# A change to a kernel

A Trainium2 kernel in raw Bass. Each change is traced through the code before it is run; then its result is given, and at the end why.

## The inputs

From the reference program:

~~~python
kernel_name = 'mk_conv_seq_d4_conv_nhwc768_r4_d43897'
~~~

The reference program's inputs, by name, type and shape:

~~~text
x: float32 [4, 16, 16, 192]
L0_conv_norm1_scale: float32 [192]
L0_conv_norm1_bias: float32 [192]
L0_conv_qkv_w: float32 [192, 576]
L0_conv_qkv_b: float32 [576]
L0_conv_rel_pos_h: float32 [27, 16]
L0_conv_rel_pos_w: float32 [27, 16]
L0_conv_proj_w: float32 [192, 192]
L0_conv_proj_b: float32 [192]
L0_conv_norm2_scale: float32 [192]
L0_conv_norm2_bias: float32 [192]
L0_conv_fc1_w: float32 [192, 768]
L0_conv_fc1_b: float32 [768]
L0_conv_fc2_w: float32 [768, 192]
L0_conv_fc2_b: float32 [192]
L1_conv_w1: float32 [8, 24, 24, 2]
L1_conv_b1: float32 [8, 24, 2]
L1_conv_w2: float32 [8, 24, 24, 2]
L1_conv_b2: float32 [8, 24, 2]
L2_conv_ln1_w: float32 [192]
L2_conv_ln1_b: float32 [192]
L2_conv_qkv_w: float32 [192, 576]
L2_conv_qkv_b: float32 [576]
L2_conv_proj_w: float32 [192, 192]
L2_conv_proj_b: float32 [192]
L2_conv_rel_pos_h: float32 [27, 16]
L2_conv_rel_pos_w: float32 [27, 16]
L2_conv_ln2_w: float32 [192]
L2_conv_ln2_b: float32 [192]
L2_conv_fc1_w: float32 [192, 768]
L2_conv_fc1_b: float32 [768]
L2_conv_fc2_w: float32 [768, 192]
L2_conv_fc2_b: float32 [192]
L3_conv_w1: float32 [2, 8, 24, 24]
L3_conv_b1: float32 [2, 8, 24]
L3_conv_w2: float32 [2, 8, 24, 24]
L3_conv_b2: float32 [2, 8, 24]
~~~

## The kernel

This version passes the check below. Parts that the changes do not touch are left out, as marked.

~~~python
from contextlib import ExitStack
import numpy as np
import concourse.bass as bass
from concourse import mybir
F32 = mybir.dt.float32
ALU = mybir.AluOpType
ACT = mybir.ActivationFunctionType
AX = mybir.AxisListType.X
IMAGES, SIDE, CH = 4, 16, 192
WIN = 14
EDGE = SIDE - WIN
PLACES = SIDE * SIDE
TOKENS = IMAGES * PLACES
TILES = TOKENS // 128
HALF = CH // 2
REST = CH - 128
HEADS, HD = 12, 16
SLOTS = HEADS // 4
GROUP = 2 * HD
# ... lines 20 to 22 left out
MAIN_KEYS = WIN * WIN
RIGHT = IMAGES * WIN * EDGE
LOW = IMAGES * EDGE * SIDE
MAX_ROW, ONE_ROW = 2 * WIN, GROUP - 1
EDGE_QUERIES = (RIGHT, LOW)
CORNER_PADS = EDGE * (WIN - EDGE)
EDGE_KEYS = (RIGHT + WIN * (WIN - EDGE), LOW + CORNER_PADS + (WIN - EDGE) * WIN)
# ... lines 30 to 32 left out
MODES = SIDE * HALF_COLS
MCHUNK = MODES // 2
FULL = 128
LEFT = MODES - FULL
LEFT_AT = IMAGES * FULL
OUT_ORDER = (1, 3, 0, 2)
# ... lines 39 to 44 stand in the diff
def _keys(places, n):
    out = np.zeros((GROUP, n), np.float32)
    out[MAX_ROW] = 1.0
    for at in range(n):
        if at < len(places) and places[at] is not None:
            i, j = places[at]
            out[i, at] = out[WIN + j, at] = 4.0
# ... lines 52 to 54 left out
def _edge_places():
    right = [(b, r, w) for b in range(IMAGES) for r in range(WIN) for w in range(WIN, SIDE)]
    low = [(b, r, w) for b in range(IMAGES) for r in range(WIN, SIDE) for w in range(SIDE)]
# ... lines 58 to 63 left out
def _edge_codes():
    real, _ = _edge_places()
    asking, asked = np.zeros((2, 32, 2, 2, 128), np.float32), np.zeros((2, 32, 2, 2, CODED), np.float32)
    asking, asked = asking[0], asked[0]
    for kind in range(2):
        rows = HD * (1 - kind) + np.arange(2 * IMAGES)
# ... lines 70 to 77 left out
def _slot_columns():
    out = np.zeros((GROUP, 2 * SLOTS + 1), np.float32)
    for slot in range(SLOTS):
        rows = slice(HD, GROUP) if slot == 1 else slice(0, HD)
# ... lines 82 to 88 left out
    for b, rows in enumerate(left):
        for (part, k), (sign, src) in rows.items():
# ... lines 91 to 93 left out
def constants():
# ... lines 95 to 105 left out
    inverse = _by_modes(np.fft.irfft2(spec, s=(SIDE, SIDE), norm="ortho").reshape(2, MODES, PLACES),
# ... lines 107 to 130 left out
PROJ = [("c", chunk, part, "dve" if chunk else "act") for part in range(2) for chunk in range(CHUNKS)]
# ... lines 132 to 139 left out
    return sum(4 if p[0] in ("rel_h", "rel_w") else 1 for p in PROJ[:j + 1])
# ... lines 141 to 143 left out
GROUPS = [(slot, b) for slot in range(2) for b in range(IMAGES)]
GROUPS += [(slot, b) for slot in range(SLOTS) for b in (RIGHT_WIN, LOW_WIN)]
GROUPS += [(SLOTS - 1, b) for b in range(IMAGES)]
N_GROUPS = len(GROUPS)
AHEAD = 2
P_RING = 2
M_RING = 3
OUT_AT = {b: GROUPS.index((SLOTS - 1, b)) + 1 for b in range(IMAGES)}
EDGES = [n for n, (_, b) in enumerate(GROUPS) if b >= IMAGES]
def queries(b):
    return MAIN_KEYS if b < IMAGES else EDGE_QUERIES[b - IMAGES]
def key_tiles(b):
    return 2 if b < IMAGES else 3
def parts(b):
    return 2 if b < IMAGES else 1
PIECES = [(n, part) for n, (_, b) in enumerate(GROUPS) for part in range(parts(b))]
FIRST_PIECES = PIECES.index((AHEAD, 0)) + 1
def piece_bank(i):
# ... lines 162 to 167 stand in the diff
def edge_ready(n):
    return R_EDGES + 2 * n + 2
def out_bank(b):
    return b if b < 2 else 4 + b
def weighed_in(n):
    return 7 if n == N_GROUPS - 1 else 4
def sums_turned(n):
    return 3 * n + 1
def inverted(n):
    return 3 * n + 2
def inverses_turned(n):
# ... lines 179 to 184 stand in the diff
    pass
def build(nc, t, out):
    ctx = ExitStack()
    with ctx:
        def sb(name, shape):
            return ctx.enter_context(nc.sbuf_tensor(name, shape, F32))
        def sem(name):
            return ctx.enter_context(nc.semaphore(name))
        m = Named()
        m.banks = ctx.enter_context(nc.psum_tensor("banks", [128, 8, 512], F32))
        m.bank = [m.banks[:, i] for i in range(8)]
        m.x = sb("x_tok", [128, IMAGES, 2, CH])
        m.xb = sb("x_plus_bias", [128, IMAGES, 2, CH])
# ... lines 198 to 204 stand in the diff
        m.stats = sb("stats", [128, TILES, 6])
        m.meanvar = sb("meanvar", [128, TILES, 2])
        m.var, m.std, m.rstd = (sb(n, [128, TILES]) for n in ("var_eps", "std", "rstd"))
        m.negmax = sb("negmax", [128, 2, 32])
        m.negmaxT = sb("negmaxT", [128, M_RING, 32])
        m.o = sb("o_and_sums", [128, 2, 7 * 32])
        m.turned = sb("o_turned", [128, 2, 7 * 32])
        m.recip = sb("recip", [128, 2, 7])
# ... lines 213 to 218 stand in the diff
            n = int(np.prod(dims))
            view = base[0:rows, at:at + n]
            names = "abcde"[:len(dims)]
            if len(dims) > 1:
                view = view.rearrange(f"p ({' '.join(names)}) -> p {' '.join(names)}",
                                      **{k: d for k, d in zip(names, dims)})
            return view, at + n
# ... lines 226 to 232 stand in the diff
        m.xf, at = carve(arena, 0, HALF, 2, 2, IMAGES * MODES)
        m.o2, at = carve(arena, at, 128, 2, IMAGES, CH)
        m.o2_left, at = carve(arena, at, 128, CH)
        m.clip1, at = carve(arena, at, 128, 2, 2 * CH)
        m.o1, at = carve(arena, at, HALF + 1, 2, 2, IMAGES * MODES)
        m.mix, at = carve(arena, 0, 128, 4, 2, CH)
        m.ef, at = carve(arena, at, 128, 2, 2, CH)
        m.hpart, at = carve(arena, at, 128, 2, 2 * CH)
        m.z, at = carve(arena, at, HALF, 2, 2, IMAGES, MODES)
        m.an, at = carve(arena, at, HALF, 2, IMAGES * MODES)
        m.ak, at = carve(arena, at, HALF, 2, IMAGES * MODES)
        qflat = att
        m.o1n, at = carve(qflat, 0, HALF, 2, 2, IMAGES * MODES)
        m.o2k, at = carve(qflat, at, HALF, 2, IMAGES * MODES)
        m.s, at = carve(qflat, at, HALF, 2, IMAGES * MODES)
        m.clip3, at = carve(qflat, at, HALF, 2, IMAGES * MODES)
        m.hs, at = carve(qflat, at, HALF, 2, IMAGES * MODES)
        m.hef, at = carve(qflat, at, HALF, 2, 2, MODES)
        m.gb, at = carve(qflat, at, 128, 2, IMAGES, CH)
        m.gb_left, at = carve(qflat, at, 128, CH)
# ... lines 253 to 269 left out
        x_loaded = [sem(f"x_loaded{b}") for b in range(IMAGES)]
        ident_loaded = sem("ident_loaded")
        att_loaded, edges_loaded = sem("att_loaded"), sem("edges_loaded")
        spectral_loaded = sem("spectral_loaded")
        spare_set, ones_set, v_ones_set = sem("spare_set"), sem("ones_set"), sem("v_ones_set")
        o1_ones_set = sem("o1_ones_set")
        space_back_loaded = sem("space_back_loaded")
        weights_mixed = sem("weights_mixed")
        stored = sem("stored")
        def stage(name, takers="act dve"):
            s = Named()
            s.pe = sem(f"{name}_pe")
            s.act = sem(f"{name}_act") if "act" in takers else None
            s.dve = sem(f"{name}_dve") if "dve" in takers else None
            return s
        def attention_sems(l):
            s = Named()
            s.loaded = {n: sem(f"{n}{l}_loaded") for n in ("vecs", "qkv", "rel", "rows", "late")}
# ... lines 288 to 290 left out
            for k in range(2):
                n = stage(f"ln{l}_{k}")
                n.stats, n.mean, n.var, n.std, n.rstd, n.done = (sem(f"ln{l}_{k}_{q}") for q in ("stats", "mean", "var", "std", "rstd", "done"))
                s.ln.append(n)
# ... lines 295 to 303 stand in the diff
        S1.fwd, S1.mlp1 = stage("s1_fwd"), stage("s1_mlp1")
        S1.mlp2, S1.inv = stage("s1_mlp2", "dve"), stage("s1_inv", "dve")
        S1.clipped = sem("s1_clipped")
        S3 = Named()
# ... lines 308 to 310 left out
        S3.mixed, S3.ef, S3.s, S3.clipped = sem("s3_mixed"), sem("s3_ef"), sem("s3_s"), sem("s3_clipped")
        S3.shrunk, S3.hef, S3.hs = sem("s3_shrunk"), sem("s3_hef"), sem("s3_hs")
        def raster(ap):
            return ap.rearrange("k (b r w) -> k b r w", b=IMAGES, r=SIDE)
        def inner(ap):
            return raster(ap)[:, :, 0:WIN, 0:WIN]
        def window(ap, e):
            return raster(ap)[:, :, 0:WIN, WIN:SIDE] if e == 0 else raster(ap)[:, :, WIN:SIDE, :]
        def as_window(ap, e):
            n = EDGE_QUERIES[e]
            return ap[:, 0:n].rearrange("k (b r w) -> k b r w", b=IMAGES, r=WIN if e == 0 else EDGE)
        def by_columns(ap):
            return ap.rearrange("k (b w r) -> k b w r", b=2, r=SIDE)
        def row(j):
            return slice(GROUP * j, GROUP * (j + 1))
        def queries_of(slot, b, j):
            if b < IMAGES:
                return inner(m.q[row(j), slot])[:, b], inner(m.r[row(j), slot])[:, b]
            n, e = queries(b), b - IMAGES
            return m.edgeQ[row(j), slot, e, 0:n], m.edgeR[row(j), slot, e, 0:n]
        def keys_of(slot, b, j, tile):
            if b < IMAGES:
                at = PLACES * b + 128 * tile
                return m.k[row(j), slot // 2, at:at + 128], c["keys"][row(j), 128 * tile:128 * (tile + 1)]
            at, e = slice(128 * tile, 128 * (tile + 1)), b - IMAGES
# ... lines 336 to 342 stand in the diff
        S1_MLP2 = (0, 1, IMAGES, 2, 3)
        S1_MLP2_BANK = (0, 1, 2, 3, 2)
        def split(ap, b):
            return ap[..., FULL * b:FULL * (b + 1)], ap[..., LEFT_AT + LEFT * b:LEFT_AT + LEFT * (b + 1)]
        block = ctx.enter_context(nc.Block())
        @block.sync
        def _(sp):
# ... lines 350 to 355 left out
            sp.dma_start(c["slot_cols"][:], t["slot_cols"]).then_inc(ident_loaded, 16)
# ... lines 357 to 374 left out
            for l in range(2):
# ... lines 376 to 395 left out
                for j in range(4):
                    sp.dma_start(m.k[GROUP * j:GROUP * j + HD, 1], m.k[GROUP * j + HD:GROUP * (j + 1), 1]).then_inc(s.k_moved, 16)
                sp.wait_ge(s.edge_inputs, R_EDGES)
                for n, (slot, b) in enumerate(GROUPS):
                    sp.wait_ge(s.maxT, n + 1)
                    for block in range(4):
                        lo, src = 32 * block, m.negmaxT[:, n % M_RING, :]
                        if b >= IMAGES:
                            dst, src = m.edgeR[MAX_ROW::GROUP, slot, b - IMAGES, lo:lo + 32], src[lo:lo + 4]
                        else:
                            dst = m.r[MAX_ROW::GROUP, slot, PLACES * b:PLACES * (b + 1)].rearrange("j (a q) -> j a q", a=2)[:, :, lo:lo + 32]
                            src = src[lo:lo + 8]
                            if block == 3:
                                dst, src = dst[:, 0], src[::2]
                        sp.dma_start(dst, src).then_inc(s.max_rows[n % M_RING], 16)
            out_dram = out.rearrange("b h w c -> b (h w) c").rearrange("b (t p) c -> b p t c", p=128)
            for n, b in enumerate(OUT_ORDER):
                sp.wait_ge(S3.inv.dve, n + 1)
                sp.dma_start(out_dram[b], m.xb[:, b]).then_inc(stored, 16)
# ... lines 415 to 422 stand in the diff
                pool.wait_ge(s.ln[0].dve, 2)
                for half in range(2):
                    for e in range(2):
                        pool.tensor_copy(as_window(m.yEdge[:, half, e], e), window(m.yT[:, half], e)).then_inc(s.edge_inputs, 1)
                pool.wait_ge(s.proj_in.dve, taken_out(job("rel_h", SIDE // 2 - 1, 0))[1])
                for slot in range(SLOTS):
                    pool.tensor_copy(as_window(m.edgeR[:, slot, 0], 0), window(m.r[:, slot], 0)).then_inc(s.edge_inputs, 1)
                pool.wait_ge(s.loaded["vecs"], 16 * 2)
                pool.wait_ge(ident_loaded, 16 * 2)
                pool.wait_ge(edges_loaded, 16 * 3)
                def edge(n):
                    slot, b = GROUPS[EDGES[n]]
                    e = b - IMAGES
                    real, kind = EDGE_QUERIES[e], slot % 2
                    if e == 1:
                        pool.tensor_copy(as_window(m.edgeR[:, slot, 1], 1), window(m.r[:, slot], 1))
                    pool.tensor_tensor(as_window(m.edgeQ[:, slot, e], e), window(m.q[:, slot], e), as_window(c["query_codes"][:, kind, e], e), ALU.add)
                    if slot == 2:
                        pool.wait_ge(s.k_moved, 16 * 4)
                    pool.tensor_scalar(as_window(m.edgeK[:, slot, e], e), window(m.k[:, slot // 2], e),
                                       c["slot_cols"][:, SLOTS + slot:SLOTS + slot + 1], None, ALU.mult).then_inc(s.edge_inputs, 1)
                    bias = wl["vecs"][:, 13 + slot:14 + slot]
                    pool.tensor_scalar(m.edgeK[:, slot, e, real:CODED], c["key_codes"][:, kind, e, real:CODED], bias, None, ALU.add)
                    pool.tensor_copy(m.edgeK[:, slot, e, CODED:], bias.broadcast_to([128, 3 * 128 - CODED]))
                    pool.wait_ge(s.edge_inputs, edge_masked(n))
                    pool.tensor_tensor(m.edgeK[:, slot, e, 0:real], m.edgeK[:, slot, e, 0:real], c["key_codes"][:, kind, e, 0:real], ALU.add)\
                        .then_inc(s.edge_inputs, 1)
                def divide(n):
# ... lines 451 to 461 stand in the diff
                    divide(n)
                    if n + 2 < len(EDGES):
                        edge(n + 2)
                    elif n + 2 < len(EDGES) + IMAGES:
# ... lines 466 to 468 left out
                        pool.tensor_tensor(m.xb[:, b], m.x[:, b], wl["rows"][:, 0:1].broadcast_to([128, 2, CH]), ALU.add)\
                            .then_inc(s.bias_added, 1)
                pool.wait_ge(s.fc1.act, HID_TILES)
                for b in range(IMAGES):
                    pool.wait_ge(s.out_proj.dve, b + 1)
                    pool.tensor_tensor(m.xb[:, b], m.x[:, b], wl["rows"][:, 1:2].broadcast_to([128, 2, CH]), ALU.add)\
# ... lines 475 to 477 left out
            pool.tensor_scalar(f1.w1[:, 2], f1.w1[:, 1], -1.0, None, ALU.mult).then_inc(weights_mixed, 1)
            pool.tensor_scalar(f1.w2[0:HALF, 2], f1.w2[0:HALF, 1], -1.0, None, ALU.mult).then_inc(weights_mixed, 1)
            pool.tensor_copy(f1.w2[0:HALF, 3], f1.w2[0:HALF, 0]).then_inc(weights_mixed, 1)
            pool.tensor_tensor(f3.mixw[:, :, 0], f3.w[:, :, 0], f3.w[:, :, 1], ALU.add).then_inc(weights_mixed, 1)
            pool.tensor_tensor(f3.mixw[:, :, 1], f3.w[:, :, 0], f3.w[:, :, 1], ALU.subtract).then_inc(weights_mixed, 1)
            pool.wait_ge(weights_mixed, 5)
            pool.tensor_scalar(f3.mixw[:], f3.mixw[:], 0.5, None, ALU.mult).then_inc(weights_mixed, 1)
            attention(1, lambda eng, b: eng.wait_ge(S1.inv.dve, b + 1))
        @block.tensor
        def _(pe):
            mm = nc.tensor.matmul
# ... lines 489 to 492 left out
                        last = nc.tensor.transpose(m.bank[bank0 + 2 * g + half][:, 128 * i:128 * (i + 1)],
                                                   m.xn[:, 4 * g + i, REST * half:REST * half + 128], c["ident"][:])
                        if i == 3:
                            last.then_inc(ln.pe, 1)
# ... lines 497 to 506 stand in the diff
            def open_bank(s, j):
                if j >= 8:
                    wait_for(pe, s.proj_in, *taken_out(j - 8))
                return m.bank[job_bank(j)]
            def project(l, first, last):
                s, wl = A[l], w[l]
                for short in (False, True):
                    for j in range(first, last):
                        kind, g, part, _ = PROJ[j]
                        bank = m.bank[job_bank(j)] if short else open_bank(s, j)
                        rows = rest_rows(j) if short else slice(0, 128)
                        if kind == "c":
                            if not short and g == 0:
                                if part == 1:
                                    turn_norm(s.ln[0], 0, 1)
                                pe.wait_ge(s.ln[0].act, part + 1)
                                pe.wait_ge(s.ln[0].dve, part + 1)
                            half = (j + short) % 2
                            ins = mm(bank[:, :], wl["qkv"][rows, half, 128 * g:128 * (g + 1)], m.yT[rows, half, 512 * part:512 * (part + 1)],
                                     start=not short, stop=short)
                        elif kind == "v_edge":
# ... lines 528 to 530 left out
                            ins = mm(bank[0:n, 0:CH], m.yEdge[rows, half, g, 0:n], wl["qkv"][rows, half, 2 * CH:3 * CH],
                                     start=not short, stop=short)
                        if short:
                            ins.then_inc(s.proj_in.pe, 1)
            def project_values(l):
                s, wl = A[l], w[l]
# ... lines 537 to 543 left out
                for pair in range(first, first + IMAGES, 2):
                    for tile in range(2):
                        for j in (pair, pair + 1):
                            rows, at = rest_rows(j), 128 * (2 * (j - first) + tile)
                            ins = mm(m.bank[job_bank(j)][:, CH * tile:CH * (tile + 1)], m.yT[rows, 1 - j % 2, at:at + 128],
                                     wl["qkv"][rows, 1 - j % 2, 2 * CH:3 * CH], start=False, stop=True, skip_group_check=True)
                            if tile == 1:
                                ins.then_inc(s.proj_in.pe, 1)
            def relate(l, j):
                s, wl = A[l], w[l]
                kind, g, _, _ = PROJ[j]
# ... lines 555 to 559 left out
                for n in range(2):
                    at = 2 * g + n
                    for quad in range(4):
                        q = (m.q if kind == "rel_h" else m.qw)[row(quad)].rearrange("k s (b r w) -> k s b r w", b=IMAGES, r=SIDE)
                        ins = mm(bank[row(quad), 192 * n:192 * (n + 1)], wl["rel"][row(quad), 0 if kind == "rel_h" else 1, at % WIN],
                                 q[:, :, :, at], start=True, stop=True)
                        if n == 1:
                            ins.then_inc(s.proj_in.pe, 1)
            def score(l, i):
                s = A[l]
                n, part = PIECES[i]
                slot, b = GROUPS[n]
                bank0 = piece_bank(i)
                if i == 0:
                    wait_for(pe, s.proj_in, *taken_out(job("rel_h", SIDE // 2 - 1, 0)))
                    wait_for(pe, s.proj_in, *taken_out(job("rel_w", SIDE // 2 - 1, 0)))
# ... lines 576 to 581 stand in the diff
                    pe.wait_ge(edges_loaded, 16 * 3)
                    pe.wait_ge(s.edge_inputs, edge_ready(EDGES.index(n)))
                for with_rel in (False, True):
                    for j in range(4):
                        if b < IMAGES:
                            at = PLACES * b + 128 * part
                            o = m.bank[bank0 + j][:, 0:MAIN_KEYS]
                            asking = (m.r if with_rel else m.q)[row(j), slot, at:at + 128]
                            if with_rel:
                                asked = c["keys"][row(j)].rearrange("k (r w) -> k r w", r=SIDE)[:, 0:WIN, 0:WIN]
                            else:
                                asked = inner(m.k[row(j), slot // 2])[:, b]
# ... lines 594 to 598 left out
                        ins = mm(o, asking, asked, start=not with_rel, stop=with_rel)
                        if with_rel:
                            ins.then_inc(s.scores, 1)
            def turn(l, n):
# ... lines 603 to 613 left out
                for tile in range(key_tiles(b)):
                    for with_rel in (False, True):
                        for j in range(4):
                            last = mm(m.bank[4 + j][:, cols * tile:cols * (tile + 1)], keys_of(slot, b, j, tile)[with_rel],
                                      queries_of(slot, b, j)[with_rel], start=not with_rel, stop=with_rel)
                            if with_rel and tile == key_tiles(b) - 1:
                                last.then_inc(s.turned, 1)
            def weigh(l, n):
                s = A[l]
                slot, b = GROUPS[n]
                pe.wait_ge(s.probs, min(4 * (n + 1) + 1, 4 * N_GROUPS))
                cols, tiles = queries(b), key_tiles(b)
# ... lines 626 to 631 left out
            def attention(l):
                s, wl = A[l], w[l]
                if l == 0:
                    pe.wait_ge(ones_set, 1)
                    for _ in range(WARM_UPS):
                        mm(m.bank[7][:, 0:2 * MAIN_KEYS], m.probsT[:, 0, 0, 0:128], m.probsT[:, 0, 0, :], start=True, stop=True)
# ... lines 638 to 643 left out
                for j in range(job("rel_w", 0, 0), len(PROJ)):
                    relate(l, j)
                for i in range(FIRST_PIECES):
                    score(l, i)
# ... lines 648 to 658 stand in the diff
                    if n + AHEAD < N_GROUPS:
                        score(l, PIECES.index((n + AHEAD, parts(GROUPS[n + AHEAD][1]) - 1)))
                    if n > 0:
                        weigh(l, n - 1)
                    if n + AHEAD + 1 < N_GROUPS and parts(GROUPS[n + AHEAD + 1][1]) == 2:
                        score(l, PIECES.index((n + AHEAD + 1, 0)))
                    for b in range(2):
                        if n == OUT_AT[b] + 1:
                            if b == 0:
                                pe.wait_ge(s.max, len(PIECES))
                            out_project(s, wl, b)
                weigh(l, N_GROUPS - 1)
                out_project(s, wl, 2)
                turn_norm(s.ln[1], 4, 0)
                def fc1(j, short):
# ... lines 674 to 682 left out
                    rows, half = rest_rows(j) if short else slice(0, 128), (j + short) % 2
                    ins = mm(m.bank[j % 8][:, :], wl["fc1"][rows, half, 128 * hid:128 * (hid + 1)], m.yT[rows, half, 512 * g:512 * (g + 1)],
                             start=not short, stop=short)
                    if short:
                        ins.then_inc(s.fc1.pe, 1)
                for first in range(0, 2 * HID_TILES, 4):
# ... lines 689 to 692 left out
                    if first == 0:
                        pe.wait_ge(s.pv_out, N_GROUPS)
# ... lines 695 to 705 left out
            def spectral1():
# ... lines 707 to 718 left out
                for j in range(8):
                    g, half, part = j // 4, j // 2 % 2, j % 2
# ... lines 721 to 748 left out
                def inverse(b):
                    pe.wait_ge(S1.mlp2.dve, 1 + max(S1_MLP2.index(b), S1_MLP2.index(IMAGES)))
                    for tile in range(2):
                        for n, (row, o2) in enumerate(((0, m.o2[:, 0, b]), (1, m.o2[:, 1, b]), (2 + b, m.o2_left[:, :]))):
                            last = mm(m.bank[4 + b][:, CH * tile:CH * (tile + 1)], c["inverse"][:, row, 128 * tile:128 * (tile + 1)], o2,
                                      start=n == 0, stop=n == 2)
# ... lines 755 to 763 left out
            def spectral3():
# ... lines 765 to 790 left out
                for j in range(8):
# ... lines 792 to 797 left out
                    lo = slice(HALF * half, HALF * (half + 1))
# ... lines 799 to 801 left out
                for half in range(2):
                    lo = slice(HALF * half, HALF * (half + 1))
# ... lines 804 to 851 left out
        def _(act):
            run = nc.scalar.activation
            def load_table(func, at=0):
                run(m.spare[:, at:at + 1], m.spare[:, 3:4], func)
            def root(ln, g):
                act.wait_ge(ln.var, g + 1)
                run(m.std[:, 4 * g:4 * g + 4], m.var[:, 4 * g:4 * g + 4], ACT.Sqrt).then_inc(ln.std, 1)
            def take_norm(wl, ln, bank0, col, g):
                act.wait_ge(ln.pe, 2 * g + 1)
                run(m.yT[:, 0, 512 * g:512 * (g + 1)], m.bank[bank0 + 2 * g][:, :], ACT.Identity,
                    scale=wl["vecs"][:, col:col + 1], bias=wl["vecs"][:, col + 2:col + 3]).then_inc(ln.act, 1)
            def attention(l):
                s, wl = A[l], w[l]
                load_table(ACT.Sqrt)
                for g in range(2):
                    root(s.ln[0], g)
                    act.wait_ge(s.loaded["vecs"], 16 * 2)
# ... lines 869 to 871 left out
                for j, (kind, g, part, who) in enumerate(PROJ):
# ... lines 873 to 876 left out
                    if kind == "c":
                        for slot in range(2):
                            cols = slice(512 * part, 512 * (part + 1))
                            by = c["slot_cols"][:, slot:slot + 1], m.q_bias[:, l, slot:slot + 1]
                            run(m.q[:, slot, cols], bank[:, :], ACT.Identity, scale=by[0], bias=by[1])
                            ins = run(by_columns(m.qw[:, slot, cols]), bank[:, :].rearrange("k (b r w) -> k b w r", b=2, r=SIDE), ACT.Identity,
                                      scale=by[0], bias=by[1])
                    elif kind == "rel_w":
# ... lines 885 to 899 stand in the diff
                    if n >= 2:
                        act.wait_ge(s.weighed, attended(n - 2))
                    run(m.o[:, n % 2, 0:cols], m.bank[weighed_in(n)][:, 0:cols], ACT.Copy).then_inc(s.pv_out, 1)
                for n, (slot, b) in enumerate(GROUPS):
                    act.wait_ge(s.turned, 4 * (n + 1))
                    if n >= P_RING:
                        act.wait_ge(s.pv, 4 * (n - P_RING + 1))
# ... lines 907 to 914 stand in the diff
                take_norm(wl, s.ln[1], 4, 9, 0)
                load_table(ACT.Gelu)
                for j in range(2 * HID_TILES):
                    g, hid = divmod(j, HID_TILES)
# ... lines 919 to 922 left out
                    if j == 4:
                        take_norm(wl, s.ln[1], 4, 9, 1)
                    act.wait_ge(s.fc1.pe, j + 1)
                    run(m.hidT[:, hid, 512 * g:512 * (g + 1)], m.bank[j % 8][:, :], ACT.Gelu, bias=wl["cols"][:, hid:hid + 1])\
                        .then_inc(s.fc1.act, 1)
            def spectral1():
                for j in range(0, 8, 2):
# ... lines 930 to 934 left out
                    run(left, src[:, :, FULL:MODES], ACT.Copy, scale=1.0 / SIDE).then_inc(S1.fwd.act, 1)
# ... lines 936 to 941 left out
            def spectral3():
# ... lines 943 to 946 left out
                for j in range(8):
# ... lines 948 to 951 left out
                    if mix == 3:
                        dst = m.hpart[0:HALF, half, 0:2 * MODES]
                        run(dst, m.bank[j % 4][0:HALF, 0:2 * MODES], ACT.Copy).then_inc(S3.fwd.act, 1)
# ... lines 955 to 957 left out
                for j in (0, 2):
                    act.wait_ge(S3.chan.pe, j + 1)
                    run(m.ak[:, j // 2, 0:2 * MODES], m.bank[4 + j][0:HALF, 0:2 * MODES], ACT.Copy).then_inc(S3.chan.act, 1)
# ... lines 961 to 971 left out
                for j, dst in jobs:
# ... lines 973 to 976 left out
                    run(dst, src, ACT.Copy).then_inc(S3.back.act, 1)
# ... lines 978 to 983 left out
        def _(dve):
# ... lines 985 to 987 left out
            def normalise(wl, ln, x_ready, eps, bank0, col, meanwhile=None, taken=0):
                def take_norm(g):
                    dve.wait_ge(ln.pe, 2 * g + 2)
                    dve.tensor_scalar(m.yT[:, 1, 512 * g:512 * (g + 1)], m.bank[bank0 + 2 * g + 1][:, :],
                                      wl["vecs"][:, col + 1:col + 2], wl["vecs"][:, col + 3:col + 4], ALU.mult, ALU.add).then_inc(ln.dve, 1)
                for g in range(2):
# ... lines 994 to 1003 left out
                    dve.tensor_scalar(m.var[:, 4 * g:4 * g + 4], m.meanvar[:, 4 * g:4 * g + 4, 1], eps, None, ALU.add).then_inc(ln.var, 1)
# ... lines 1005 to 1007 left out
                    dve.reciprocal(m.rstd[:, 4 * g:4 * g + 4], m.std[:, 4 * g:4 * g + 4]).then_inc(ln.rstd, 1)
                    dve.wait_ge(ln.rstd, g + 1)
                    for i in range(4 * g, 4 * g + 4):
                        dve.tensor_scalar(m.xn[:, i], m.x[:, i // 2, i % 2], m.meanvar[:, i, 0:1], m.rstd[:, i:i + 1],
                                          ALU.subtract, ALU.mult).then_inc(ln.done, 1)
                take_norm(1)
            def attention(l, x_ready, meanwhile=None):
                s, wl = A[l], w[l]
                def first_input(b):
                    x_ready(b)
                    if b == 2:
                        dve.wait_ge(s.loaded["vecs"], 16 * 2)
                        dve.wait_ge(ident_loaded, 16 * 2)
                        dve.tensor_tensor(m.q_bias[:, l], wl["vecs"][:, 4:7], c["slot_cols"][:, 0:SLOTS], ALU.mult).then_inc(s.bias_scaled, 1)
# ... lines 1022 to 1029 left out
                def take_job(j):
                    kind, g, part, who = PROJ[j]
                    dve.wait_ge(s.proj_in.pe, produced(j))
                    bank = m.bank[job_bank(j)]
                    if kind == "c":
                        cols = slice(512 * part, 512 * (part + 1))
                        if g == 2:
                            by = c["slot_cols"][:, 2:3], m.q_bias[:, l, 2:3]
                            dve.tensor_scalar(m.q[:, 2, cols], bank[:, :], *by, ALU.mult, ALU.add)
                            dve.tensor_scalar(by_columns(m.qw[:, 2, cols]), bank[:, :].rearrange("k (b r w) -> k b w r", b=2, r=SIDE), *by,
                                              ALU.mult, ALU.add)
                        ins = dve.tensor_scalar(m.k[:, g - 1, cols], bank[:, :], wl["vecs"][:, 6 + g:7 + g], None, ALU.add)
                    else:
# ... lines 1043 to 1045 left out
                        ins = dve.tensor_tensor(at, bank[:, 0:2 * 192].rearrange("k (r n w) -> k r n w", r=2, w=SIDE), at, ALU.add)
                    ins.then_inc(s.proj_in.dve, 1)
                def take_max(i):
                    n, part = PIECES[i]
# ... lines 1050 to 1056 stand in the diff
                        rows = slice(0, queries(b))
                        dve.tensor_reduce(at[rows, 0:4], m.banks[rows, bank0:bank0 + 4, 0:EDGE_KEYS[b - IMAGES]], AX, ALU.max, negate=True)\
                           .then_inc(s.max, 1)
                    if part < parts(b) - 1:
                        return
                    if n >= M_RING:
                        ring, landed = max_landed(n - M_RING)
                        dve.wait_ge(s.max_rows[ring], landed)
# ... lines 1065 to 1070 stand in the diff
                    dve.wait_ge(s.pv_out, n + 1)
                    if l == 0 and n == 0:
# ... lines 1073 to 1079 stand in the diff
                    dve.transpose(m.inverse[:, ring].rearrange("k (n c) -> k n c", c=GROUP),
                                  m.recip[:, ring].unsqueeze(2).broadcast_to([128, 7, GROUP])).then_inc(s.inverted, 1)
                for j, (kind, g, part, who) in enumerate(PROJ):
                    if who == "dve":
                        take_job(j)
                for i in range(FIRST_PIECES):
                    take_max(i)
                dve.wait_ge(s.out_proj.pe, 1)
                dve.wait_ge(s.loaded["rows"], 16)
                dve.tensor_tensor(wl["rows"][:, 0], m.bank[7][:, 0:CH], wl["rows"][:, 0], ALU.add).then_inc(s.bias_scaled, 1)
                for n in range(N_GROUPS):
                    if n + AHEAD < N_GROUPS:
# ... lines 1092 to 1106 left out
            def spectral1():
                dve.memset(m.o1[HALF:HALF + 1, :, 0], 1.0).then_inc(o1_ones_set, 1)
                for j in range(1, 8, 2):
# ... lines 1110 to 1114 left out
                    dve.tensor_scalar(left, src[:, :, FULL:MODES], 1.0 / SIDE, None, ALU.mult).then_inc(S1.fwd.dve, 1)
                for j in range(1, 8, 2):
# ... lines 1117 to 1119 left out
                    dve.tensor_scalar(m.o1[0:HALF, half, 1, cols], m.bank[4 + j % 4][0:HALF, 0:cols.stop - cols.start],
                                      f1.b1[:, 1, half:half + 1], 0.0, ALU.add, ALU.max).then_inc(S1.mlp1.dve, 1)
# ... lines 1122 to 1140 left out
            def unmix(dst, g, h, stage_sem):
# ... lines 1142 to 1144 left out
                dve.tensor_tensor(dst(1, 3), g[1], h[0], ALU.add).then_inc(stage_sem, 1)
            def spectral3():
                dve.wait_ge(A[1].fc2.dve, IMAGES)
                dve.tensor_tensor(m.mix[:, 2:4], m.x[:, 0:2], m.x[:, 2:4], ALU.subtract).then_inc(S3.mixed, 1)
                dve.tensor_tensor(m.ef[:], m.x[:, 0:2], m.x[:, 2:4], ALU.add).then_inc(S3.ef, 1)
                dve.wait_ge(S3.ef, 1)
                dve.tensor_tensor(m.mix[:, 0], m.ef[:, 0], m.ef[:, 1], ALU.add).then_inc(S3.mixed, 1)
# ... lines 1152 to 1165 left out
                for j in range(1, 8, 2):
                    half, g = j // 4, j // 2 % 2
                    dve.wait_ge(S3.mlp1.pe, j + 1)
                    dve.tensor_scalar(m.o1n[0:HALF, half, 1, 2 * MODES * g:2 * MODES * (g + 1)], m.bank[j % 4][0:HALF, 0:2 * MODES],
                                      f3.b[:, 0, 1, half:half + 1], 0.0, ALU.add, ALU.max).then_inc(S3.mlp1.dve, 1)
                sv = m.s.rearrange("k d (b n) -> k d b n", b=IMAGES)
                for half in range(2):
                    for g in range(2):
                        cols = slice(2 * MODES * g, 2 * MODES * (g + 1))
                        dve.wait_ge(S3.o2nk.pe, 2 * half + g + 1)
                        dve.scalar_tensor_tensor(m.s[:, half, cols], m.bank[2 * half + g][0:HALF, 0:2 * MODES], f3.b[:, 1, 1, half:half + 1],
                                                 m.o2k[:, half, cols], ALU.add, ALU.add).then_inc(S3.s, 1)
# ... lines 1178 to 1184 left out
                    for dst, n in ((full, slice(0, FULL)), (left, slice(FULL, MODES))):
                        dve.tensor_tensor(dst[:, 2:4], sv[:, half, 0:2, n], sv[:, half, 2:4, n], ALU.subtract).then_inc(S3.hs, 1)
                    dve.tensor_tensor(m.hef[:, half], sv[:, half, 0:2], sv[:, half, 2:4], ALU.add).then_inc(S3.hef, 1)
                    dve.wait_ge(S3.hef, half + 1)
                    for dst, n in ((full, slice(0, FULL)), (left, slice(FULL, MODES))):
                        dve.tensor_tensor(dst[:, 0], m.hef[:, half, 0, n], m.hef[:, half, 1, n], ALU.add).then_inc(S3.hs, 1)
                        dve.tensor_tensor(dst[:, 1], m.hef[:, half, 0, n], m.hef[:, half, 1, n], ALU.subtract).then_inc(S3.hs, 1)
# ... lines 1192 to 1195 left out
                for n, b in enumerate(OUT_ORDER):
                    dve.wait_ge(S3.inv.pe, n + 1)
                    dve.scalar_tensor_tensor(m.xb[:, b], m.bank[1 + n][:, 0:2 * CH].rearrange("k (t c) -> k t c", t=2),
                                             1.0 / (TOKENS * CH), m.x[:, b], ALU.mult, ALU.add).then_inc(S3.inv.dve, 1)
# ... lines 1200 to 1211 left out
def _block_diagonal(blocks):
    n = blocks.shape[-1]
    out = np.zeros((HALF, 2, HALF), blocks.dtype)
    for i in range(8):
        lo = n * (i % 4)
        out[lo:lo + n, i // 4, lo:lo + n] = blocks[i]
    return out
def _laid_out(a):
    out = {"x": a["x"]}
    names = [("norm1_scale", "norm1_bias", "norm2_scale", "norm2_bias"), ("ln1_w", "ln1_b", "ln2_w", "ln2_b")]
    for l, (layer, (s1, b1, s2, b2)) in enumerate(zip(("L0_conv_", "L2_conv_"), names)):
        g = lambda n: a[layer + n]
        qb, kb, vb = g("qkv_b").reshape(3, CH)
        vecs = np.zeros((128, 13 + 2 * SLOTS), np.float32)
        for at, v in ((0, g(s1)), (2, g(b1)), (9, g(s2)), (11, g(b2))):
            vecs[:, at:at + 2] = _split(v)
        heads = lambda v, slot: v.reshape(-1, SLOTS, 4, HD)[:, slot]
        paired = lambda v, u: np.concatenate([v, u], -1).reshape(v.shape[:-2] + (128,))
        chunks = lambda q, k: [paired(heads(q, 0), heads(q, 1)), paired(heads(k, 0), heads(k, 1)), paired(heads(q, 2), heads(k, 2))]
        for at, v in zip((4, 7, 6), chunks(qb, kb)):
            vecs[:, at] = v[0]
# ... lines 1233 to 1239 stand in the diff
        rel = np.zeros((2, HD, 2, WIN, GROUP), np.float32)
        for n, table in enumerate((g("rel_pos_h"), g("rel_pos_w"))):
            for at in range(WIN):
# ... lines 1243 to 1253 stand in the diff
    out["f1_w1"] = np.stack([_block_diagonal(w1[..., i]) for i in range(2)], 1)
    out["f1_b1"] = np.stack([_halves(a["L1_conv_b1"][..., i].reshape(-1)) for i in range(2)], 1)
    f1_w2 = np.zeros((HALF + 1, 2, 2, HALF), np.float32)
    for i in range(2):
        f1_w2[:HALF, i] = _block_diagonal(w2[..., i])
        f1_w2[HALF, i] = a["L1_conv_b2"][..., i].reshape(2, HALF)
    out["f1_w2"] = f1_w2
    out["f3_w"] = np.stack([np.stack([_block_diagonal(a[f"L3_conv_{n}"][i]).reshape(HALF, 2 * HALF) for i in range(2)], 1)
                            for n in ("w1", "w2")], 1)
    out["f3_b"] = np.stack([np.stack([_halves(a[f"L3_conv_{n}"][i].reshape(-1)) for i in range(2)], 1)
# ... lines 1264 to 1280 left out
~~~

## The check

Each version is built for the chip and then run in the instruction-level simulator with its race detector on. The run must end, and the outputs must be finite and agree with the reference within bounds. A version can fail by a data race, a semaphore race, a deadlock, NaN or inf, wrong values, a read of memory that it has not written, or a refusal by the build. The simulator fills memory that was never written with NaN and refuses most reads of bytes that still belong to an earlier tile. The race detector takes semaphore waits and drains, with what follows from them, as order. Queue order serves between TensorE's matmuls and transposes, except in the row-tile case below; on another engine it does not order a compute instruction's write after an earlier compute instruction's read, whatever the distance. It also counts as data races, when nothing orders them, two engines on one PSUM bank and 32-partition quadrant, reads included; two matmuls from different row tiles of one tiling mode into one bank and quadrant; and two Pool instructions in which different Q7 cores both read or both write the same 16 partitions, the cores being counted from each operand's start partition. A wait on an engine's compute instruction covers its earlier compute instructions. Most reads of SBUF or PSUM bytes last written under another tensor's name are refused, padding included.

## Change 1, to the kernel above

~~~diff
--- before.py
+++ after.py
@@ -39,6 +39,9 @@
 LAMBDA = 0.01
 EPS = (1e-6, 1e-5)
 WARM_UPS = 3
+V_STEP = 4 * GROUP + HD
+V_BLOCK = (0, 4 * GROUP, 2 * V_STEP)
+VALUE_HALF = (0, 1, 0)
 def _places():
     h, w = np.divmod(np.arange(PLACES), SIDE)
     return h, w
@@ -162,6 +165,10 @@
     return 4 * (i % 2) if i < FIRST_PIECES else 0
 def max_before(i):
     return i - 1 if i < FIRST_PIECES else i
+def halved(i):
+    return i >= FIRST_PIECES and GROUPS[PIECES[i][0]][1] < IMAGES
+def copied(i):
+    return sum(halved(k) for k in range(i + 1))
 Y_EDGES, R_EDGES = 4, 4 + SLOTS
 def edge_masked(n):
     return R_EDGES + 2 * n + 1
@@ -179,6 +186,8 @@
     return 3 * n + 3
 def attended(n):
     return n + 1
+def divided(n):
+    return sum((1, 2, 0)[slot] for slot, _ in GROUPS[:n]) + 1
 def max_landed(n):
     return n % M_RING, 16 * 4 * (n // M_RING + 1)
 class Named:
@@ -198,7 +207,7 @@
         m.yT = sb("yT", [128, 2, TOKENS])
         m.xn = sb("normed", [128, TILES, CH])
         m.yEdge = sb("yT_edges", [128, 2, 2, 128])
-        m.v = sb("v_and_ones", [128, TILES + 3, HEADS, GROUP])
+        m.v = sb("v_and_ones", [128, TILES + 3, SLOTS * V_STEP])
         m.edgeQ = sb("edge_q", [128, SLOTS, 2, 128])
         m.edgeR = sb("edge_rel", [128, SLOTS, 2, 128])
         m.edgeK = sb("edge_k", [128, SLOTS, 2, 3 * 128])
@@ -213,6 +222,7 @@
         m.inverse = sb("inverse_sums", [128, 2, 7 * 32])
         m.q_bias = sb("q_bias", [128, 2, SLOTS])
         m.spare = sb("spare", [128, 4])
+        m.scores = sb("scores", [128, 2, 2, MAIN_KEYS])
         arena = sb("arena", [128, 8 * TOKENS])
         att = sb("attention_arena", [128, 11 * TOKENS])
         def carve(base, at, rows, *dims):
@@ -226,7 +236,7 @@
         m.q, at = carve(att, 0, 128, SLOTS, TOKENS)
         m.r, at = carve(att, at, 128, SLOTS, TOKENS)
         m.k, at = carve(att, at, 128, 2, TOKENS)
-        m.oT, _ = carve(att, at, 128, SLOTS, TOKENS)
+        m.oT, _ = carve(att, at, 128, 2, TOKENS)
         m.qw, _ = carve(att, at, 128, SLOTS, TOKENS)
         m.hidT, _ = carve(arena, 0, 128, HID_TILES, TOKENS)
         m.probsT, _ = carve(arena, 0, 128, P_RING, 4, 2 * MAIN_KEYS)
@@ -295,9 +305,11 @@
             s.bias_scaled, s.bias_added = sem(f"bias_scaled{l}"), sem(f"bias_added{l}")
             s.k_moved, s.edge_inputs = sem(f"k_moved{l}"), sem(f"edge_inputs{l}")
             s.scores, s.max, s.maxT = sem(f"scores{l}"), sem(f"max{l}"), sem(f"maxT{l}")
+            s.copied, s.max_copied = sem(f"copied{l}"), sem(f"max_copied{l}")
             s.max_rows = [sem(f"max_rows{l}_{n}") for n in range(M_RING)]
             s.turned, s.probs, s.pv = sem(f"turned{l}"), sem(f"probs{l}"), sem(f"pv{l}")
             s.pv_out, s.inverted, s.weighed = sem(f"pv_out{l}"), sem(f"inverted{l}"), sem(f"weighed{l}")
+            s.divided = sem(f"divided{l}")
             return s
         A = [attention_sems(0), attention_sems(1)]
         S1 = Named()
@@ -336,7 +348,14 @@
             return m.edgeK[row(j), slot, e, at], c["edge_keys"][row(j), e, at]
         def values_of(slot, b, j, tile):
             at = 2 * b + tile if b < IMAGES else TILES + b - IMAGES if tile == 0 else TILES + 2
-            return m.v[:, at, 4 * slot + j]
+            lo = V_BLOCK[slot] + GROUP * j
+            return m.v[:, at, lo:lo + GROUP]
+        def v_part(slot, half, tiles=slice(None), rows=slice(None)):
+            heads = m.v[rows, tiles, V_BLOCK[slot]:V_BLOCK[slot] + 4 * GROUP].rearrange("k t (h c) -> k t h c", c=GROUP)
+            return heads[:, :, :, HD * half:HD * (half + 1)]
+        def v_values(tile, rows=slice(None)):
+            wide = m.v[rows, tile, 0:SLOTS * V_STEP].rearrange("k (s n) -> k s n", s=SLOTS)
+            return wide[:, :, 0:4 * GROUP].rearrange("k s (h c) -> k s h c", c=GROUP)[:, :, :, 0:HD]
         def wait_for(eng, st, who, n):
             eng.wait_ge(st.act if who == "act" else st.dve, n)
         S1_COLS = (slice(0, 2 * FULL), slice(2 * FULL, IMAGES * MODES))
@@ -415,8 +434,10 @@
             sp.wait_ge(stored, 16 * IMAGES)
         @block.gpsimd
         def _(pool):
-            pool.memset(m.v[:, :, :, HD:GROUP], 1.0).then_inc(v_ones_set, 1)
-            pool.memset(m.v[:, TILES:TILES + 3, :, 0:HD], 0.0).then_inc(v_ones_set, 1)
+            pool.memset(m.v[:, TILES:TILES + 3, :], 0.0).then_inc(v_ones_set, 1)
+            pool.wait_ge(v_ones_set, 1)
+            for slot in range(SLOTS):
+                pool.memset(v_part(slot, 1 - VALUE_HALF[slot]), 1.0).then_inc(v_ones_set, 1)
             def attention(l, x_ready):
                 s, wl = A[l], w[l]
                 pool.wait_ge(s.ln[0].act, 2)
@@ -451,11 +472,23 @@
                     slot, b = GROUPS[n]
                     cols, ring = queries(b), n % 2
                     if b < IMAGES:
-                        dst, shape = inner(m.oT[:, slot])[:, b], lambda ap: ap[:, 0:cols].rearrange("k (r w) -> k r w", r=WIN)
+                        dst, shape = inner(m.oT[:, slot // 2])[:, b], lambda ap: ap[:, 0:cols].rearrange("k (r w) -> k r w", r=WIN)
                     else:
-                        dst, shape = window(m.oT[:, slot], b - IMAGES), lambda ap: as_window(ap, b - IMAGES)
+                        dst, shape = window(m.oT[:, slot // 2], b - IMAGES), lambda ap: as_window(ap, b - IMAGES)
                     pool.wait_ge(s.inverted, inverses_turned(n))
-                    pool.tensor_tensor(dst, shape(m.o[:, ring]), shape(m.inverse[:, ring]), ALU.mult).then_inc(s.weighed, 1)
+                    own = c["slot_cols"][:, SLOTS + slot:SLOTS + slot + 1]
+                    o = shape(m.o[:, ring])
+                    if slot == 2:
+                        pool.tensor_tensor(dst, o, shape(m.inverse[:, ring]), ALU.mult).then_inc(s.weighed, 1)
+                        return
+                    pool.tensor_tensor(o, o, shape(m.inverse[:, ring]), ALU.mult).then_inc(s.divided, 1)
+                    pool.wait_ge(s.divided, divided(n))
+                    if slot == 0:
+                        pool.tensor_scalar(dst, o, own, None, ALU.mult).then_inc(s.weighed, 1)
+                        return
+                    pool.tensor_scalar(o, o, own, None, ALU.mult).then_inc(s.divided, 1)
+                    pool.wait_ge(s.divided, divided(n) + 1)
+                    pool.tensor_tensor(dst, dst, o, ALU.add).then_inc(s.weighed, 1)
                 edge(0)
                 edge(1)
                 for n in range(N_GROUPS):
@@ -497,10 +530,10 @@
             def out_project(s, wl, b):
                 pe.wait_ge(s.weighed, attended(OUT_AT[b] - 1))
                 for tile in range(2):
-                    for slot in range(SLOTS):
+                    for part in range(2):
                         at = PLACES * b + 128 * tile
-                        last = mm(m.bank[out_bank(b)][:, CH * tile:CH * (tile + 1)], m.oT[:, slot, at:at + 128], wl["proj"][:, slot],
-                                  start=slot == 0, stop=slot == SLOTS - 1)
+                        last = mm(m.bank[out_bank(b)][:, CH * tile:CH * (tile + 1)], m.oT[:, part, at:at + 128], wl["proj"][:, part],
+                                  start=part == 0, stop=part == 1)
                 last.then_inc(s.out_proj.pe, 1)
             def rest_rows(n):
                 return slice(REST, 128) if n % 2 == 0 else slice(0, REST)
@@ -576,6 +609,8 @@
                     pe.wait_ge(att_loaded, 16)
                 if max_before(i) > 0:
                     pe.wait_ge(s.max, max_before(i))
+                    if copied(i - 1) > 0:
+                        pe.wait_ge(s.copied, copied(i - 1))
                 if slot == SLOTS - 1:
                     pe.wait_ge(s.k_moved, 16 * 4)
                 if b >= IMAGES:
@@ -648,11 +683,11 @@
                 pe.wait_ge(s.loaded["late"], 16 * 3)
                 pe.wait_ge(s.loaded["vecs"], 16 * 2)
                 pe.wait_ge(s.max, max(i for i in range(FIRST_PIECES) if piece_bank(i) == 4) + 1)
-                for slot in range(SLOTS):
-                    last = mm(m.bank[7][:, 0:CH], wl["vecs"][:, 16 + slot:17 + slot].broadcast_to([128, 128]), wl["proj"][:, slot],
-                              start=slot == 0, stop=slot == SLOTS - 1)
+                for part in range(2):
+                    last = mm(m.bank[7][:, 0:CH], wl["vecs"][:, 16 + part:17 + part].broadcast_to([128, 128]), wl["proj"][:, part],
+                              start=part == 0, stop=part == 1)
                 last.then_inc(s.out_proj.pe, 1)
-                pe.wait_ge(v_ones_set, 2)
+                pe.wait_ge(v_ones_set, 1 + SLOTS)
                 wait_for(pe, s.proj_in, *taken_out(job("v_edge", 1, 0)))
                 for n in range(N_GROUPS):
                     turn(l, n)
@@ -885,15 +920,22 @@
                         ins = run(m.r[:, :, :].rearrange("k s (n w) -> k w (s n)", w=SIDE)[:, 2 * g:2 * g + 2],
                                   bank[:, 0:2 * 192].rearrange("k (w n) -> k w n", w=2), ACT.Identity, bias=c["slot_cols"][:, 2 * SLOTS:2 * SLOTS + 1])
                     elif kind == "v":
-                        ins = run(m.v[:, 2 * g:2 * g + 2, :, 0:HD], bank[:, 0:2 * CH].rearrange("k (t h c) -> k t h c", t=2, c=HD), ACT.Copy)
+                        for tile in range(2):
+                            ins = run(v_values(2 * g + tile), bank[:, CH * tile:CH * (tile + 1)].rearrange("k (s h c) -> k s h c", s=SLOTS, c=HD), ACT.Copy)
                     else:
                         if l == 0:
-                            act.wait_ge(v_ones_set, 2)
+                            act.wait_ge(v_ones_set, 1 + SLOTS)
                         n = EDGE_QUERIES[g]
-                        ins = run(m.v[0:n, TILES + g, :, 0:HD], bank[0:n, 0:CH].rearrange("k (h c) -> k h c", c=HD), ACT.Copy)
+                        ins = run(v_values(TILES + g, slice(0, n)), bank[0:n, 0:CH].rearrange("k (s h c) -> k s h c", s=SLOTS, c=HD), ACT.Copy)
                     ins.then_inc(s.proj_in.act, 1)
                     if j == job("rel_w", SIDE // 2 - 1, 0):
                         load_table(ACT.Exp)
+                def copy_scores(i):
+                    k = copied(i)
+                    act.wait_ge(s.scores, 4 * (i + 1))
+                    if k > 2:
+                        act.wait_ge(s.max_copied, k - 2)
+                    run(m.scores[:, k % 2], m.banks[:, 2:4, 0:MAIN_KEYS], ACT.Copy).then_inc(s.copied, 1)
                 def take_weighed(n):
                     cols = queries(GROUPS[n][1])
                     act.wait_ge(s.pv, 4 * (n + 1))
@@ -907,8 +949,14 @@
                     cols = queries(b) * key_tiles(b)
                     for j in range(4):
                         run(m.probsT[:, n % P_RING, j, 0:cols], m.bank[4 + j][:, 0:cols], ACT.Exp).then_inc(s.probs, 1)
+                        if j == 1 and n + AHEAD < N_GROUPS:
+                            i = PIECES.index((n + AHEAD, parts(GROUPS[n + AHEAD][1]) - 1))
+                            if halved(i):
+                                copy_scores(i)
                     if n > 0:
                         take_weighed(n - 1)
+                    if n + AHEAD + 1 < N_GROUPS and halved(PIECES.index((n + AHEAD + 1, 0))):
+                        copy_scores(PIECES.index((n + AHEAD + 1, 0)))
                 take_weighed(N_GROUPS - 1)
                 load_table(ACT.Sqrt)
                 root(s.ln[1], 0)
@@ -1050,7 +1098,12 @@
                     slot, b = GROUPS[n]
                     at, bank0 = m.negmax[:, n % 2], piece_bank(i)
                     dve.wait_ge(s.scores, 4 * (i + 1))
-                    if b < IMAGES:
+                    if halved(i):
+                        dst = at[:, 0:8].rearrange("k (j a) -> k a j", a=2)[:, part]
+                        dve.tensor_reduce(dst[:, 0:2], m.banks[:, 0:2, 0:MAIN_KEYS], AX, ALU.max, negate=True).then_inc(s.max, 1)
+                        dve.wait_ge(s.copied, copied(i))
+                        dve.tensor_reduce(dst[:, 2:4], m.scores[:, copied(i) % 2], AX, ALU.max, negate=True).then_inc(s.max_copied, 1)
+                    elif b < IMAGES:
                         dve.tensor_reduce(at[:, 0:8].rearrange("k (j a) -> k a j", a=2)[:, part], m.banks[:, bank0:bank0 + 4, 0:MAIN_KEYS],
                                           AX, ALU.max, negate=True).then_inc(s.max, 1)
                     else:
@@ -1065,6 +1118,8 @@
                     if l == 0 and n == 0:
                         dve.wait_ge(ones_set, 2)
                     dve.wait_ge(s.max, i + 1)
+                    if copied(i) > 0:
+                        dve.wait_ge(s.max_copied, copied(i))
                     dve.transpose(m.negmaxT[:, n % M_RING], at).then_inc(s.maxT, 1)
                 def invert(n):
                     ring = n % 2
@@ -1073,7 +1128,7 @@
                         dve.wait_ge(ones_set, 3)
                     dve.transpose(m.turned[:, ring], m.o[:, ring]).then_inc(s.inverted, 1)
                     dve.wait_ge(s.inverted, sums_turned(n))
-                    dve.reciprocal(m.recip[:, ring], m.turned[:, ring].rearrange("k (n c) -> k n c", c=GROUP)[:, :, HD]).then_inc(s.inverted, 1)
+                    dve.reciprocal(m.recip[:, ring], m.turned[:, ring].rearrange("k (n c) -> k n c", c=GROUP)[:, :, HD * (1 - VALUE_HALF[GROUPS[n][0]])]).then_inc(s.inverted, 1)
                     dve.wait_ge(s.inverted, inverted(n))
                     if n >= 2:
                         dve.wait_ge(s.weighed, attended(n - 2))
@@ -1233,7 +1288,7 @@
         vecs[:, 5], vecs[:, 8] = vecs[:, 4], vecs[:, 6]
         for slot in range(SLOTS):
             vecs.reshape(4, 2, HD, -1)[:, slot % 2, :, 13 + slot] = heads(kb, slot)[0]
-            vecs.reshape(4, 2, HD, -1)[:, 0, :, 16 + slot] = heads(vb, slot)[0]
+            vecs.reshape(4, 2, HD, -1)[:, slot % 2, :, 16 + slot // 2] = heads(vb, slot)[0]
         out[f"vecs{l}"] = vecs
         qw, kw, vw = np.split(g("qkv_w"), 3, 1)
         out[f"qkv{l}"] = _split(np.concatenate(chunks(qw, kw) + [vw], 1))
@@ -1243,11 +1298,12 @@
                 rel[:, :, n, at, WIN * n:WIN * (n + 1)] = table[at + WIN - 1 - np.arange(WIN)].T
         out[f"rel{l}"] = np.tile(rel.reshape(GROUP, 2, WIN, GROUP), (4, 1, 1, 1))
         cols = np.ascontiguousarray(g("fc1_b").reshape(HID_TILES, 128).T)
-        proj = np.zeros((4, 2, HD, SLOTS, CH), np.float32)
-        proj[:, 0] = g("proj_w").reshape(SLOTS, 4, HD, CH).transpose(1, 2, 0, 3)
+        proj = np.zeros((4, 2, HD, 2, CH), np.float32)
+        by_slot = g("proj_w").reshape(SLOTS, 4, HD, CH)
+        proj[:, 0, :, 0], proj[:, 1, :, 0], proj[:, 0, :, 1] = by_slot[0], by_slot[1], by_slot[2]
         out[f"cols{l}"] = cols
         out[f"rows{l}"] = np.broadcast_to(np.stack([g("proj_b"), g("fc2_b")]), (128, 2, CH))
-        out[f"proj{l}"] = proj.reshape(128, SLOTS, CH)
+        out[f"proj{l}"] = proj.reshape(128, 2, CH)
         out[f"fc1{l}"] = _split(g("fc1_w"))
         out[f"fc2{l}"] = g("fc2_w").reshape(HID_TILES, 128, CH).transpose(1, 0, 2)
     w1, w2 = a["L1_conv_w1"], a["L1_conv_w2"]
~~~

### Trace

1. The diff, hunk by hunk.
- Constants: `V_STEP` = 144, `V_BLOCK` = (0, 128, 288), `VALUE_HALF` = (0, 1, 0).
- Helpers: `halved`, `copied`, `divided`.
- `m.v` becomes [128, 11, 432]; `m.scores` [128, 2, 2, 196] is new; `m.oT` shrinks to two parts.
- Semaphores `copied`, `max_copied` and `divided` are added per layer.
- Views: `values_of`, `v_part`, `v_values`.
- Pool: the `m.v` memsets, and `divide`, which now writes `m.o` in place.
- PE: `out_project` and the bias matmul over two parts, a wait on `copied` in `score`, and `v_ones_set` at 4.
- ACT: v writes per tile, and `copy_scores` of banks 2-3.
- DVE: a split maximum, a wait on `max_copied`, and a new sum column in the reciprocal.
- Host: `vecs` columns 16-17, and `proj` as [128, 2, CH].

2. Layout of `m.v`. `values_of` gives slot 0 columns 32j, slot 1 128+32j, slot 2 288+32j. `v_values` steps 144 and takes 16 of each 32: 0+32h, 144+32h, 288+32h. For slot 1 that is the second half of each group, ending at 255, which matches `VALUE_HALF[1]` = 1. `v_part(slot, 1 - VALUE_HALF[slot])` puts ones in the other half. Columns 256-287 and 416-431 of the main tiles stay unwritten; is any of them read? No `values_of` range touches them.

3. The memsets. The zero memset covers tiles 8-10 and increments to 1. `pool.wait_ge(v_ones_set, 1)` orders the ones after it, and the three ones memsets are disjoint, giving 4. PE and the ACT edge copy both wait for `1 + SLOTS` = 4. All start at partition 0, so each Q7 core stays in its own partitions. Edge tiles keep zeros in their value columns until ACT fills them.

4. ACT v writes. Each output is [k, s, h, c], with the input `bank[:, CH * tile:CH * (tile + 1)]` split as 3 x 4 x 16. Only the second of the two carries the increment, and a wait on it covers the earlier one.

5. Split maximum. Pieces 0-4 are the first five, so i = 5, which is (2, 1), is the first halved one. DVE reads banks 0-1 and ACT copies banks 2-3, so no bank is shared. For i = 6, PE waits `max` 6 and `copied(5)` = 1 before overwriting. `m.scores[k % 2]` is reused only after `max_copied` >= k-2 (k = 3 waits 1). The transpose waits both `max` and `max_copied`, so all four maxima have landed.

6. Can `copy_scores` deadlock? In ACT trip n the last piece of n+2 is copied after exp j = 1. PE issues that score right after `turn(l, n)`, and ACT waited for that turn at the trip's head. The score needs `copied(i - 1)`, the copy of (n+2, 0), made at the end of ACT trip n-1. That copy follows `take_weighed(n-2)`, fed by `weigh` in PE trip n-1, ahead of the score of (n+2, 0). No printed wait closes a cycle; DVE's exact loop order is partly left out.

7. Banks 0-1 in `out_project` follow `pe.wait_ge(s.max, len(PIECES))`. The last copy of banks 2-3 reaches PE through `max_copied`, the transpose, `maxT`, the DMA and `max_rows`, before `fc1` can reuse them.

8. `divide` counts. Slot 0 adds one to `divided`, slot 1 two, slot 2 none. n = 0 waits 1; n = 4 waits 5, then 6; n = 10 (prior: six of slot 0, four of slot 1) waits 15, then 16. Each matches. Slot 1's `tensor_tensor(dst, dst, o, ALU.add)` reads what slot 0 wrote groups earlier; the wait on a later Pool instruction covers that write. n = 8, 9 precede n = 10, 11, so the windows are written too. `weighed` still rises once per group, on the last reader of `o`.

9. In-place writes against DVE's transpose of `m.o`: Pool first waits `inverses_turned(n)` = 3n+3, later than the transpose's 3n+1. Ordered. ACT's rewrite of the ring waits `weighed` of n-2. Also ordered.

10. Projection. Part 0 holds slot 0 in half 0 and slot 1 in half 1, both masked; host `proj` and `vecs[..., 16 + slot // 2]` agree. Part 1's half 1 carries about 1, against zero rows of `proj`. Finite and right. The SBUF allocation of `proj` is left out.

11. Who reads columns of `m.o` that the current group did not write? `dve.transpose(m.turned[:, ring], m.o[:, ring])` reads all 224 columns, and the reciprocal takes all seven blocks at row `HD * (1 - VALUE_HALF[...])`: row 16 for slots 0 and 2, row 0 for slot 1. ACT refreshes only `0:cols`, which is 196 for images, 112 for RIGHT and 128 for LOW.

12. Ring 0 by hand. n = 6 is (1, 2): 196 columns, and Pool runs `pool.tensor_scalar(o, o, own, None, ALU.mult)` in place. `own` must be 0 on rows 0-15 for slot 1, since the addition into slot 0's part depends on it; the line filling it is left out, but `rows = slice(HD, GROUP) if slot == 1` agrees. Rows 0-15 of columns 0-195 become 0 in every group of 32.
n = 8 is (0, RIGHT): ACT and Pool write columns 0-111 only. Its reciprocal reads row 16, stale slot 1 values, ordinarily nonzero.
n = 10 is (1, RIGHT): again only columns 0-111 are refreshed. Its reciprocal reads row 0, and columns 112-195 there still hold the exact zeros of n = 6. The result is 1/0 = inf in `m.recip`, then in `m.inverse` after the broadcast transpose.

13. Ring 1 does the same: n = 7 leaves zeros, n = 9 writes 128 columns, and n = 11 takes the reciprocal of zeros in columns 128-195. In the old code the sum rows kept raw positive sums, so stale columns were harmless.

14. Does the inf reach an output? Pool reads `m.inverse` only through `shape(...)`, columns 0-111 or 0-127, so the result would stay finite. The inf still arises on the way, on every schedule, because `weighed` orders n = 6, 8 and 10.

15. Weighing. Races, counts, banks and layout close on the printed lines. The one fault is the reciprocal of masked stale sums at n = 10 in layer 0, an inf on the way. The forecast is a failure on inf; the doubt is whether an unused inf is caught.

Verdict before the run: it produces NaN or inf (chance of passing: 27 in 100).

### Result

The version produced NaN or inf.

~~~text
NonfiniteError: recip has 10752 nonfinite elements, 37.5%
~~~

## Trying a fix

Step 12 found it: at n = 10, columns 112-195 of `m.o` give 84 x 4 = 336 infinite reciprocals, read 32 times each by the broadcast, hence 10752 in `recip`. The repair here keeps slot 1's sum rows positive: its mask goes into `m.turned`.

~~~diff
--- before.py
+++ after.py
@@ -487,7 +487,8 @@
                         pool.tensor_scalar(dst, o, own, None, ALU.mult).then_inc(s.weighed, 1)
                         return
-                    pool.tensor_scalar(o, o, own, None, ALU.mult).then_inc(s.divided, 1)
+                    masked = shape(m.turned[:, ring])
+                    pool.tensor_scalar(masked, o, own, None, ALU.mult).then_inc(s.divided, 1)
                     pool.wait_ge(s.divided, divided(n) + 1)
-                    pool.tensor_tensor(dst, dst, o, ALU.add).then_inc(s.weighed, 1)
+                    pool.tensor_tensor(dst, dst, masked, ALU.add).then_inc(s.weighed, 1)
                 edge(0)
                 edge(1)
~~~

Slot 1's sum rows now stay near 1, so n = 10 and n = 11 invert positive numbers. `inverses_turned(n)` puts the reciprocal's read of `m.turned` before Pool's write; `weighed`, then `pv_out`, puts the add before the next transpose there. Counts and space stay. Slots 0 and 2 still invert stale slot 1 values at row 16, ordinarily nonzero. The chief doubt is a later fault, in values or races, that the inf hid. Chance of passing: 80 in 100.

The patched version passed the check.

The run confirms that masking slot 1 into `m.turned` removes the nonfinite reciprocals without spoiling values or order; the patched version was not run on a chip. It cures the fault, keeps the two-part projection and adds no wait. The reciprocals at n = 8, 9, 12 and 13 still take stale slot 1 values at row 16, so an exact zero there would bring the inf back. Setting the columns past `cols` to a positive number before such a group's transpose would close that too.

## Why change 1 failed

The deciding rule is the check's demand for finite values, which reaches the reciprocal's result, as the broadcast transpose reads it from `m.recip`, even where no output uses it. Before the change Pool wrote its product straight to `m.oT`. So `m.o` kept ACT's raw copy, whose sum rows stayed positive, and a stale column of an earlier, wider group could be inverted.

On a chip, Pool reads `m.inverse` only in columns below `cols`, so by the code the inf never reaches `dst`; not run.

The trace in hindsight. The forecast was right. Steps 11 to 13 decided it, and the count in the message bears out step 12 exactly. Step 12 rested on the left-out line that fills `slot_cols`; the message fits its reading that `own` is 0 on rows 0-15. Step 6 left DVE's loop order partly open, and step 10 left the allocation of `proj` open; the patched version keeps both as they were and ran to the end. The result settles the doubt of step 15: the check does object to an inf that no output uses. Ring 1's repeat at n = 11 was not reached in the failing run; the patched version no longer masks `m.o`, so that repeat is gone too.

To carry over. When a buffer that was only read becomes the target of an in-place product, check every reader wider than the current write: here a full-width reciprocal met masked zeros left by an earlier, wider group in the same ring slot.
